# A change to a kernel

A Trainium2 kernel in raw Bass. Each change is traced through the code before it is run; then its result is given, and at the end why.

## The inputs

From the reference program:

~~~python
kernel_name = 'mk_xattn_ffn_d2_seqx_r8_f819a9'
~~~

The reference program's inputs, by name, type and shape:

~~~text
x: float32 [16, 128, 128]
ctx_1024: float32 [16, 77, 128]
fside_Bx16xSxS2_0: float32 [16, 16, 128, 77]
mask_Bx16xSxS2_bk0: bool [16, 16, 128, 77]
L0_xattn_Wq: float32 [1024, 128]
L0_xattn_Wk: float32 [1024, 128]
L0_xattn_Wv: float32 [1024, 128]
L0_xattn_Wo: float32 [128, 1024]
L0_xattn_bo: float32 [128]
L0_ffn_wqkv: float32 [2, 128, 1536]
L0_ffn_q_scale: float32 [2, 64]
L0_ffn_k_scale: float32 [2, 64]
L0_ffn_wo: float32 [2, 512, 128]
L0_ffn_ln_g: float32 [2, 128]
L0_ffn_ln_b: float32 [2, 128]
L0_ffn_w1: float32 [2, 128, 682]
L0_ffn_b1: float32 [2, 682]
L0_ffn_w2: float32 [2, 341, 128]
L0_ffn_b2: float32 [2, 128]
L1_xattn_Wq: float32 [128, 128]
L1_xattn_bq: float32 [128]
L1_xattn_Wk: float32 [128, 128]
L1_xattn_bk: float32 [128]
L1_xattn_Wv: float32 [128, 128]
L1_xattn_bv: float32 [128]
L1_xattn_Wo: float32 [128, 128]
L1_xattn_bo: float32 [128]
L1_ffn_clip_x: float32 [1]
L1_ffn_clip_down: float32 [1]
L1_ffn_w_gate: float32 [352, 128]
L1_ffn_w_up: float32 [352, 128]
L1_ffn_w_down: float32 [128, 352]
~~~

## The kernel

This version passes the check below. Parts that the changes do not touch are left out, as marked.

~~~python
from contextlib import ExitStack
import concourse.bass as bass
from concourse import mybir
ALU = mybir.AluOpType
ACT = mybir.ActivationFunctionType
AX = mybir.AxisListType
F32 = mybir.dt.float32
BF16 = mybir.dt.bfloat16
U8 = mybir.dt.uint8
MASKED = -1.0e30
LN_EPS = 1e-5
WINDOW = 64
QK_SCALE = 8.0
def has(k, count):
    return not isinstance(k, int) or 0 <= k < count
def need(eng, sem, value):
    if not isinstance(value, int) or value > 0:
        eng.wait_ge(sem, value)
def sweep(eng, body, first, last, steady, pairs):
    for k in range(first, steady):
        body(k, k % 2, k // 2)
    with eng.Fori(0, pairs) as p:
        for i in (steady, steady + 1):
            body(p * 2 + i, i % 2, p + i // 2)
    for k in range(steady + 2 * pairs, last + 1):
        body(k, k % 2, k // 2)
class Core:
    def __init__(self, nc, ctx, B, T, D, M):
        self.nc, self.sems = nc, []
        self.B, self.T, self.D, self.M = B, T, D, M
        self.x = self.sb(ctx, "x_all", [T, B, D])
        self.y = self.sb(ctx, "y_all", [T, B, D])
        self.hT = self.sb(ctx, "hT_all", [D, B, T])
        self.kT1 = self.sb(ctx, "kT1_all", [D, B, M])
        self.v1 = self.sb(ctx, "v1_all", [M, B, D])
        self.eye = self.sb(ctx, "eye", [128, 128])
        self.half = self.sb(ctx, "half", [128, 32])
        self.st = self.sb(ctx, "st_all", [T, B, 6])
        self.mv = self.sb(ctx, "mv_all", [T, B, 2])
        self.rs = self.sb(ctx, "rs_all", [T, B])
        self.bank = [ctx.enter_context(nc.psum_tensor(f"bank{i}", [128, 512], F32)) for i in range(8)]
    def sb(self, ctx, name, shape, dt=F32):
        return ctx.enter_context(self.nc.sbuf_tensor(name, shape, dt))
    def sem(self, name):
        self.sems.append(self.nc.alloc_semaphore(name=name))
        return self.sems[-1]
    def end_stage(self, ctx):
        self.nc.clear_and_free_semaphores(self.sems)
        self.sems = []
        self.nc.all_engine_barrier()
        ctx.close()
def on_rows(vector, rows):
    return bass.AP(vector.tensor, vector.offset, [[0, rows], *vector.ap])
def cross_attention_0(core, dram):
    nc, B, T, D, M = core.nc, core.B, core.T, core.D, core.M
    DK = 64
    H = dram["WqT0"].shape[1] // DK
    C = H // 2
    G = 4
    NG = H // G
    E = DK + 1
    SCALE = float(DK) ** 0.5
    x, y, hT, eye = core.x, core.y, core.hT, core.eye
    pj, ps, pt, pv = core.bank[0:2], core.bank[2:4], core.bank[4:6], core.bank[6:8]
    ctx = ExitStack()
    def sb(name, shape, dt=F32):
        return core.sb(ctx, "a_" + name, shape, dt)
    def sem(name):
        return core.sem("a_" + name)
    wq = sb("wq", [D, C, 128])
    wk = sb("wk", [D, C, 128])
    wv = sb("wv", [D, H * DK])
    wo = sb("wo", [128, C, D])
    bo = sb("bo", [T, D])
    wk1 = sb("wk1", [D, D])
    wv1 = sb("wv1", [D, D])
    bk1 = sb("bk1", [D, 1])
# ... lines 78 to 86 stand in the diff
    o = sb("o", [T, 2, H, DK])
    oT = sb("oT", [128, C, T])
    top = sb("top", [T, NG, G])
    rec = sb("rec", [T, 2, G])
    st = sb("st", [T, B, 6])
    mv = sb("mv", [T, B, 2])
    rs = sb("rs", [T, B])
    st1 = sb("st1", [T, 6])
    mv1 = sb("mv1", [T, 2])
    ve1 = sb("ve1", [T, 1])
    rs1 = sb("rs1", [T, 1])
    seen = sb("seen", [T, 2])
    x_loaded = sem("x_loaded")
    w_loaded = sem("w_loaded")
    unit_loaded = [sem("unit_loaded0"), sem("unit_loaded1")]
    filled = sem("filled")
    stats = sem("stats")
    varied = sem("varied")
    rooted = sem("rooted")
    normed = sem("normed")
    h_turned = sem("h_turned")
    hT_out = sem("hT_out")
# ... lines 109 to 115 stand in the diff
    s_gated = sem("s_gated")
    s_masked = sem("s_masked")
    s_topped = sem("s_topped")
    s_shifted = sem("s_shifted")
# ... lines 120 to 130 stand in the diff
        return k + 1, g + 2 - NG, 1 - par, hk + par
    with nc.Block() as block:
        @block.sync
        def _(sp):
            sp.dma_start(x[:, :, :], dram["x"].rearrange("b t d -> t b d")).then_inc(x_loaded, 16)
            sp.dma_start(eye[:, :], dram["eye"]).then_inc(x_loaded, 16)
            sp.dma_start(wk[:, :, :], dram["WkT0"].rearrange("d (c n) -> d c n", c=C)).then_inc(w_loaded, 16)
# ... lines 138 to 147 stand in the diff
            sp.dma_start(wv1[:, :], dram["Wv1"]).then_inc(w_loaded, 16)
            sp.dma_start(bk1[:, :], dram["bk1"].rearrange("(d a) -> d a", a=1)).then_inc(w_loaded, 16)
            sp.dma_start(bv1[:, :], on_rows(dram["bv1"], M)).then_inc(w_loaded, 16)
            sp.dma_start(wo[:, :, :], dram["WoT0"].rearrange("(c n) d -> n c d", c=C)).then_inc(w_loaded, 16)
            sp.dma_start(bo[:, :], on_rows(dram["bo0"], T)).then_inc(w_loaded, 16)
            load(1, 1, 0)
            sweep(sp, load, 2, B - 1, 2, (B - 2) // 2)
# ... lines 155 to 163 stand in the diff
            pool.wait_ge(w_loaded, 16 * NW)
# ... lines 165 to 173 stand in the diff
            for i in range(B // 4):
# ... lines 175 to 198 stand in the diff
                                                 ACT.Copy).then_inc(v_out, 1)
                    if has(k, B):
# ... lines 201 to 210 stand in the diff
            dve.wait_ge(x_loaded, 32)
            for b in range(B):
                nc.vector.bn_stats(st[:, b, :], x[:, b, :]).then_inc(stats, 1)
            for b in range(B):
                dve.wait_ge(stats, b + 1)
                nc.vector.bn_aggr(mv[:, b, :], st[:, b, :]).then_inc(stats, 1)
            dve.wait_ge(stats, 2 * B)
            nc.vector.tensor_scalar(mv[:, :, 1], mv[:, :, 1], LN_EPS, None, ALU.add).then_inc(varied, 1)
            dve.wait_ge(rooted, 1)
            for b in range(B):
                nc.vector.tensor_scalar(y[:, b, :], x[:, b, :], mv[:, b, 0:1], rs[:, b:b + 1],
                                        ALU.subtract, ALU.mult).then_inc(normed, 1)
            dve.wait_ge(w_loaded, 16 * NW)
            dve.wait_ge(bo_added, 1)
# ... lines 225 to 246 stand in the diff
                        if g_ == 0:
                            need(dve, o_turned, b_ * 2 - 2)
# ... lines 249 to 284 stand in the diff
            for b in range(B):
                if b % 4 == 0:
                    need(pe, hT_out, b // 4 - 1)
                pe.wait_ge(normed, b + 1)
                t = nc.tensor.transpose(pj[b // 4 % 2][:, b % 4 * T:b % 4 * T + T], y[:, b, :], eye[:, :])
                if b % 4 == 3:
# ... lines 291 to 364 stand in the diff
    nc, B, T, D = core.nc, core.B, core.T, core.D
    hT, pj = core.hT, core.bank[0:2]
    turned, out = core.sem(name + "_turned"), core.sem(name + "_out")
    lo, hi = slice(0, D // 2), slice(D // 2, D)
    def on_tensor(pe):
        for b in range(B):
            if b % 4 == 0:
                need(pe, out, b // 4 - 1)
            if made is not None:
                pe.wait_ge(made, b + 1)
            t = nc.tensor.transpose(pj[b // 4 % 2][:, b % 4 * T:b % 4 * T + T], src[:, b, :], core.eye[:, :])
            if b % 4 == 3:
                t.then_inc(turned, 1)
    def on_scalar(act):
        for i in range(B // 4):
            act.wait_ge(turned, i + 1)
            bank = pj[i % 2][:, :].rearrange("d (b t) -> d b t", t=T)
            if shifted:
                nc.scalar.activation(hT[lo, 4 * i:4 * i + 4, :], bank[lo, :, :], ACT.Copy)
                nc.scalar.activation(hT[hi, 4 * i:4 * i + 4, 1:T], bank[hi, :, 0:T - 1], ACT.Copy).then_inc(out, 1)
            else:
                nc.scalar.activation(hT[:, 4 * i:4 * i + 4, :], bank, ACT.Copy).then_inc(out, 1)
    return on_tensor, on_scalar, out
def local_attention(core, dram, layer):
    nc, B, T, D = core.nc, core.B, core.T, core.D
    DH = 64
    F = dram["wqkv"].shape[2] // 3
    H = F // DH
    C = H // 2
    G, NG = 4, H // 4
    E = DH + 1
    y, hT, eye = core.y, core.hT, core.eye
    b_oT, b_v, b_o, b_q, b_k, b_p = (core.bank[i] for i in (0, 1, 2, 3, 4, 7))
    b_s = core.bank[5:7]
    ctx = ExitStack()
    def sb(name, shape, dt=F32):
        return core.sb(ctx, f"b{layer}_{name}", shape, dt)
    def sem(name):
        return core.sem(f"b{layer}_{name}")
    w = sb("w", [D, 3 * F])
    wo = sb("wo", [128, C, D])
    cos = sb("cos", [T, 2, DH])
    sin = sb("sin", [T, 2, DH])
    gain = sb("gain", [T, 2, DH])
    ta = sb("ta", [T, 2, DH])
    tb = sb("tb", [T, 2, DH])
    far = sb("far", [T, T])
    farb = sb("farb", [T, G, T], BF16)
    eyeb = sb("eyeb", [T, T], BF16)
    hs = sb("hs", [D, 2, T])
    raw = sb("raw", [T, 2, 2, H, DH])
    sq = sb("sq", [T, 2, H, DH])
    ss = sb("ss", [T, 2, 2, H])
    ri = sb("ri", [T, 2, 2, H])
    rot = sb("rot", [T, 2, 2, H, DH])
    tmp = sb("tmp", [T, 2, H, DH])
    v = sb("v", [T, 2, H, E])
    qT = sb("qT", [128, C, T])
    kz = sb("kz", [128, C, 2, T])
    p = sb("p", [T, NG, G, T])
    pT = sb("pT", [T, NG, G, T])
    top = sb("top", [T, NG, G])
    rec = sb("rec", [T, NG, G])
    o = sb("o", [T, 2, H, DH])
    oT = sb("oT", [128, C, T])
    loaded = sem("loaded")
    filled = sem("filled")
# ... lines 432 to 435 left out
    q_full, k_full, v_full = sem("q_full"), sem("k_full"), sem("v_full")
    qk_out, v_out = sem("qk_out"), sem("v_out")
# ... lines 438 to 441 left out
    s_full, s_topped, s_shifted, p_made = sem("s_full"), sem("s_topped"), sem("s_shifted"), sem("p_made")
    p_turned, pT_out = sem("p_turned"), sem("pT_out")
    o_full, o_summed, o_out = sem("o_full"), sem("o_summed"), sem("o_out")
    o_turned, oT_out = sem("o_turned"), sem("oT_out")
    out_full, y_made = sem("out_full"), sem("y_made")
    NL = 6
    STEPS = dict(first=-1, last=B + 1, steady=3, pairs=(B - 6) // 2)
    with nc.Block() as block:
        @block.sync
        def _(sp):
            sp.dma_start(w[:, :], dram["wqkv"][layer, :, :]).then_inc(loaded, 16)
            sp.dma_start(cos[:, :, :], dram["cos"]).then_inc(loaded, 16)
            sp.dma_start(sin[:, :, :], dram["sin"]).then_inc(loaded, 16)
            sp.dma_start(gain[:, :, :], on_rows(dram["qk_gain"][layer, :, :], T)).then_inc(loaded, 16)
            sp.dma_start(far[:, :], dram["far"]).then_inc(loaded, 16)
            sp.dma_start(wo[:, :, :], dram["wo"][layer, :, :].rearrange("(c n) d -> n c d", c=C)).then_inc(loaded, 16)
        @block.gpsimd
        def _(pool):
            nc.gpsimd.memset(hT[D // 2:D, :, 0:1], 0.0).then_inc(filled, 1)
            pool.wait_ge(filled, 1)
            nc.gpsimd.memset(v[:, :, :, DH:E], 1.0).then_inc(filled, 1)
            nc.gpsimd.memset(kz[:, :, :, :], 0.0).then_inc(filled, 1)
            pool.wait_ge(tables, 3)
            def body(k, par, hk):
# ... lines 466 to 468 left out
                for i in range(2):
                    pool.wait_ge(qk_out, n * 2 + (i + 1))
                    need(pool, both_made, k * 2 + (i + 1))
                    for r in range(2):
                        at, of = slice(32 * r, 32 * r + 32), slice(32 - 32 * r, 64 - 32 * r)
                        m = nc.gpsimd.tensor_tensor(tmp[:, i, :, at], raw[:, other, i, :, of],
                                                    tb[:, i, at].unsqueeze(1).to_broadcast([T, H, 32]), ALU.mult)
                    m.then_inc(sin_made, 1)
                    if i == 0:
                        pool.wait_ge(bounded, n + 1)
                        nc.gpsimd.tensor_tensor(ri[:, other, :, :], ss[:, other, :, :],
                                                core.half[:, 0:2 * H].rearrange("t (i h) -> t i h", i=2),
                                                ALU.pow).then_inc(rooted, 1)
                    pool.wait_ge(cos_made, n * 2 + (i + 1))
                    pool.wait_ge(sin_made, n * 2 + (i + 1))
                    nc.gpsimd.tensor_tensor(rot[:, other, i, :, :], rot[:, other, i, :, :], tmp[:, i, :, :],
                                            ALU.add).then_inc(both_made, 1)
                    pool.wait_ge(both_made, n * 2 + (i + 1))
                    pool.wait_ge(rooted, n + 1)
                    nc.gpsimd.tensor_tensor(rot[:, other, i, :, :], rot[:, other, i, :, :],
                                            ri[:, other, i, :].unsqueeze(2).to_broadcast([T, H, DH]),
                                            ALU.mult).then_inc(rot_made, 1)
            sweep(pool, body, **STEPS)
        @block.scalar
        def _(act):
            act.wait_ge(filled, 3)
            turn_act(act)
            def body(k, par, hk):
                n, other = k + 1, 1 - par
                if has(n, B):
                    for i, (bank, full) in enumerate(((b_q, q_full), (b_k, k_full))):
# ... lines 500 to 502 left out
                        nc.scalar.activation(raw[:, other, i, :, :].rearrange("t h d -> t (h d)"), bank[:, :],
                                             ACT.Copy).then_inc(qk_out, 1)
# ... lines 505 to 507 left out
                for g in range(NG):
                    if has(k - 1, B):
                        act.wait_ge(p_turned, (k - 1) * NG + (g + 1))
                        need(act, o_full, (k - 2) * NG + (g + 1) if not isinstance(k, int) or k >= 2 else 0)
                        nc.scalar.activation(pT[:, g, :, :].rearrange("t h q -> t (h q)"), b_p[:, :],
                                             ACT.Copy).then_inc(pT_out, 1)
                    if g == 0 and has(k, B):
                        act.wait_ge(k_turned, k + 1)
                        for r in range(2):
                            rows = slice(64 * r, 64 * r + 64)
                            nc.scalar.activation(kz[rows, :, r, :], b_k[rows, :].rearrange("a (c t) -> a c t", t=T),
                                                 ACT.Copy).then_inc(kz_out, 1)
                for g in range(NG):
                    if has(k, B):
                        act.wait_ge(s_shifted, k * NG + (g + 1))
                        nc.scalar.activation(p[:, g, :, :], p[:, g, :, :], ACT.Exp).then_inc(p_made, 1)
                if has(n, B):
                    act.wait_ge(v_full, n + 1)
                    need(act, o_full, k * NG)
                    nc.scalar.activation(v[:, other, :, 0:DH], b_v[:, :].rearrange("t (h d) -> t h d", d=DH),
                                         ACT.Copy).then_inc(v_out, 1)
            sweep(act, body, **STEPS)
        @block.vector
        def _(dve):
            dve.wait_ge(loaded, 16 * NL)
            nc.vector.tensor_tensor(ta[:, :, :], cos[:, :, :], gain[:, :, :], ALU.mult).then_inc(tables, 1)
            for r in range(2):
                at, of = slice(32 * r, 32 * r + 32), slice(32 - 32 * r, 64 - 32 * r)
                nc.vector.tensor_tensor(tb[:, :, at], sin[:, :, at], gain[:, :, of], ALU.mult).then_inc(tables, 1)
            for i in range(G):
                nc.vector.tensor_copy(farb[:, i, :], far[:, :]).then_inc(farb_made, 1)
            nc.vector.tensor_copy(eyeb[:, :], eye[:, :]).then_inc(farb_made, 1)
            dve.wait_ge(tables, 3)
            dve.wait_ge(hT_out, B // 4)
            def stage(n, place):
                need(dve, v_full, n - 1)
                nc.vector.tensor_scalar(hs[:, place, :], hT[:, n, :], 1.0, None, ALU.mult).then_inc(h_staged, 1)
            stage(0, 0)
            def body(k, par, hk):
                n, other = k + 1, 1 - par
                if has(k, B):
                    dve.wait_ge(q_turned, k + 1)
                    nc.vector.tensor_copy(qT[:, :, :].rearrange("a c t -> a (c t)"), b_q[:, :]).then_inc(qT_out, 1)
                if has(k - 2, B):
                    dve.wait_ge(o_turned, k - 1)
                    nc.vector.tensor_copy(oT[:, :, :].rearrange("a c t -> a (c t)"), b_oT[:, :]).then_inc(oT_out, 1)
                if has(n, B):
                    for i in range(2):
                        dve.wait_ge(qk_out, n * 2 + (i + 1))
                        need(dve, q_turned if i == 0 else k_turned, n - 2 if not isinstance(k, int) or k > 1 else 0)
                        nc.vector.tensor_tensor(rot[:, other, i, :, :], raw[:, other, i, :, :],
                                                ta[:, i, :].unsqueeze(1).to_broadcast([T, H, DH]),
                                                ALU.mult).then_inc(cos_made, 1)
                    dve.wait_ge(squared, n + 1)
                    need(dve, rooted, n - 1)
                    nc.vector.tensor_reduce(ss[:, other, :, :], sq[:, :, :, :], AX.X, ALU.add).then_inc(summed, 1)
                    dve.wait_ge(summed, n + 1)
                    nc.vector.tensor_scalar(ss[:, other, :, :], ss[:, other, :, :], 1e-24, None, ALU.max).then_inc(bounded, 1)
                for g in range(NG):
                    if has(k, B):
                        dve.wait_ge(s_full, k * NG + (g + 1))
                        s = b_s[g][:, :].rearrange("t (h m) -> t h m", m=T)
                        nc.vector.tensor_reduce(top[:, g, :], s, AX.X, ALU.max).then_inc(s_topped, 1)
                        dve.wait_ge(s_topped, k * NG + (g + 1))
                        need(dve, p_turned, (k - 1) * NG + (g + 1))
                        nc.vector.tensor_tensor(p[:, g, :, :], s, top[:, g, :].unsqueeze(2).to_broadcast([T, G, T]),
                                                ALU.subtract).then_inc(s_shifted, 1)
                    if has(k - 1, B):
                        dve.wait_ge(o_full, (k - 1) * NG + (g + 1))
                        if g == 0:
                            need(dve, o_turned, k - 2)
                        src = b_o[:, 0:G * E].rearrange("t (h e) -> t h e", e=E)
                        nc.vector.reciprocal(rec[:, g, :], src[:, :, DH]).then_inc(o_summed, 1)
                        dve.wait_ge(o_summed, (k - 1) * NG + (g + 1))
                        nc.vector.tensor_tensor(o[:, other, g * G:g * G + G, :], src[:, :, 0:DH],
                                                rec[:, g, :].unsqueeze(2).to_broadcast([T, G, DH]),
                                                ALU.mult).then_inc(o_out, 1)
                    if g == 0 and has(k - 2, B):
                        dve.wait_ge(out_full, k - 1)
                        nc.vector.tensor_tensor(y[:, k - 2, :], y[:, k - 2, :], b_oT[:, 0:D], ALU.add).then_inc(y_made, 1)
                if has(k + 2, B) and isinstance(k, int) or not isinstance(k, int):
                    stage(k + 2, par)
            sweep(dve, body, **STEPS)
        @block.tensor
        def _(pe):
# ... lines 593 to 595 left out
            pe.wait_ge(farb_made, G + 1)
            def body(k, par, hk):
                n, other = k + 1, 1 - par
                if has(n, B):
                    for i, (bank, out, was, full) in enumerate(((b_q, qT_out, n - 1, q_full), (b_k, kz_out, k * 2, k_full),
                                                                (b_v, v_out, n, v_full))):
# ... lines 602 to 613 left out
                def turn_p(g):
                    pe.wait_ge(p_made, (k - 1) * NG + (g + 1))
# ... lines 616 to 618 left out
                    m.then_inc(p_turned, 1)
                def scores(g):
# ... lines 621 to 630 left out
                    m.then_inc(s_full, 1)
                def apply_p(g):
                    pe.wait_ge(pT_out, (k - 1) * NG + (g + 1))
                    pe.wait_ge(v_out, k)
# ... lines 635 to 648 left out
                if has(k - 2, B):
                    pe.wait_ge(o_out, (k - 1) * NG)
# ... lines 651 to 654 left out
                    m.then_inc(o_turned, 1)
# ... lines 656 to 660 left out
                if has(k - 2, B):
                    pe.wait_ge(oT_out, k - 1)
                    for c in range(C):
                        m = nc.tensor.matmul(b_oT[:, 0:D], oT[:, c, :], wo[:, c, :], start=(c == 0), stop=(c == C - 1))
                    m.then_inc(out_full, 1)
# ... lines 666 to 671 left out
def local_ffn(core, dram, layer):
    nc, T, D = core.nc, core.T, core.D
    J = 2
    U = core.B // J
    N = J * T
# ... lines 677 to 680 left out
    y, eye = core.y, core.eye
    b_sh, b_hT, b_g, b_a, b_out = core.bank[0], core.bank[1], core.bank[2:4], core.bank[4:6], core.bank[6]
    ctx = ExitStack()
    def sb(name, shape, dt=F32):
        return core.sb(ctx, f"c{layer}_{name}", shape, dt)
    def sem(name):
        return core.sem(f"c{layer}_{name}")
# ... lines 688 to 694 left out
    hT = sb("hT", [D, 2, N])
# ... lines 696 to 700 left out
    seen = sb("seen", [T, 2])
# ... lines 702 to 706 left out
    out_full, out_added, y_made = sem("out_full"), sem("out_added"), sem("y_made")
    NL = 5 + 3 * CH
    STEPS = dict(first=-1, last=U, steady=2, pairs=(U - 4) // 2)
    def chunk(bank, c):
        return bank[c // 2][0:sizes[c], c % 2 * N:c % 2 * N + N]
    with nc.Block() as block:
        @block.sync
        def _(sp):
            count = [0]
            def load(out, src):
                sp.dma_start(out, src).then_inc(loaded, 16)
# ... lines 718 to 730 left out
        def _(pool):
            def body(k, par, hk):
                n = k + 1
                if has(n, U):
                    pool.wait_ge(varied, n + 1)
                    nc.gpsimd.tensor_tensor(rs[:, :], mv[:, :, 1], core.half[:, 0:J], ALU.pow).then_inc(rooted, 1)
            sweep(pool, body, **STEPS)
        @block.scalar
        def _(act):
            act.wait_ge(loaded, 16 * NL)
            def body(k, par, hk):
# ... lines 742 to 749 left out
                if has(n, U):
                    act.wait_ge(turned, n + 1)
                    nc.scalar.activation(hT[:, other, :], b_hT[:, 0:N], ACT.Identity, bias=lb[:, :],
                                         scale=lg[:, 0:1]).then_inc(hT_out, 1)
            sweep(act, body, **STEPS)
        @block.vector
        def _(dve):
            dve.wait_ge(loaded, 16 * NL)
            def body(k, par, hk):
                n, other = k + 1, 1 - par
                if has(n, U):
                    need(dve, turned, k if not isinstance(k, int) or k > 0 else 0)
                    nc.vector.tensor_scalar(s[:, other, :, 0:D // 2], y[:, bass.ds(n * J, J), 0:D // 2], 1.0, None,
                                            ALU.mult).then_inc(low_made, 1)
# ... lines 764 to 778 left out
                    nc.vector.tensor_scalar(mv[:, :, 1], mv[:, :, 1], LN_EPS, None, ALU.add).then_inc(varied, 1)
# ... lines 780 to 784 left out
                if has(k, U):
                    for c in range(CH):
# ... lines 787 to 791 left out
                        nc.vector.scalar_tensor_tensor(hh[0:sizes[c], c, :], chunk(b_a, c), b1a[0:sizes[c], c:c + 1],
                                                       gl[0:sizes[c], c, :], ALU.add, ALU.mult).then_inc(h_made, 1)
                if has(k - 1, U):
                    dve.wait_ge(out_full, k)
                    at = y[:, bass.ds((k - 1) * J, J), :]
                    nc.vector.tensor_tensor(at, at, b_out[:, 0:J * D].rearrange("t (j d) -> t j d", j=J),
                                            ALU.add).then_inc(out_added, 1)
                    dve.wait_ge(out_added, k)
                    nc.vector.tensor_tensor(at, at, b2[:, :].unsqueeze(1).to_broadcast([T, J, D]), ALU.add).then_inc(y_made, 1)
            sweep(dve, body, **STEPS)
        @block.tensor
        def _(pe):
# ... lines 804 to 834 left out
def norm_stream(core, name, y_into_x=False):
    nc, B, D = core.nc, core.B, core.D
# ... lines 837 to 861 left out
def cross_attention_1(core, dram):
    nc, B, T, D, M = core.nc, core.B, core.T, core.D, core.M
    J = 2
    U = B // J
    SCALE = float(D) ** -0.5
    x, y, hT, eye = core.x, core.y, core.hT, core.eye
    b_q, b_s, b_pT, b_o, b_oT, b_out = core.bank[2:8]
    ctx = ExitStack()
    def sb(name, shape, dt=F32):
        return core.sb(ctx, "d_" + name, shape, dt)
    def sem(name):
        return core.sem("d_" + name)
    wq, wo = sb("wq", [D, D]), sb("wo", [D, D])
    bq, bo = sb("bq", [D, 1]), sb("bo", [T, D])
    qT = sb("qT", [D, 2, J, T])
    top = sb("top", [T, J])
# ... lines 878 to 883 left out
    oT = sb("oT", [D, J, T])
# ... lines 885 to 888 left out
    q_full, q_out = sem("q_full"), sem("q_out")
    s_full, s_topped, s_low, p_made = sem("s_full"), sem("s_topped"), sem("s_low"), sem("p_made")
    p_turned, pT_out = sem("p_turned"), sem("pT_out")
    o_full, o_summed, o_out = sem("o_full"), sem("o_summed"), sem("o_out")
    o_turned, oT_out = sem("o_turned"), sem("oT_out")
    out_full, x_made = sem("out_full"), sem("x_made")
    NL = 4
    STEPS = dict(first=-1, last=U + 1, steady=3, pairs=(U - 4) // 2)
    with nc.Block() as block:
        @block.sync
        def _(sp):
# ... lines 900 to 904 left out
        def _(pool):
# ... lines 906 to 911 left out
        def _(act):
# ... lines 913 to 934 left out
        def _(dve):
# ... lines 936 to 963 left out
        def _(pe):
# ... lines 965 to 1003 left out
def quantised_ffn(core, dram, out):
    nc, B, T, D = core.nc, core.B, core.T, core.D
# ... lines 1006 to 1009 left out
    N = B * T // NT
# ... lines 1011 to 1013 left out
    x, y, hT, eye = core.x, core.y, core.hT, core.eye
# ... lines 1015 to 1017 left out
    def sb(name, shape, dt=F32):
        return core.sb(ctx, "e_" + name, shape, dt)
    def sem(name):
        return core.sem("e_" + name)
# ... lines 1022 to 1045 left out
    loaded, filled, w_steps, w_turned, w_out = sem("loaded"), sem("filled"), sem("w_steps"), sem("w_turned"), sem("w_out")
# ... lines 1047 to 1053 left out
    out_full, out_scaled, out_made = sem("out_full"), sem("out_scaled"), sem("out_made")
# ... lines 1055 to 1058 left out
    def piece(i):
        t, c = divmod(i, CH)
        return c, slice(0, sizes[c]), slice(t * N, t * N + N)
    NP = CH * NT
    with nc.Block() as block:
        @block.sync
        def _(sp):
# ... lines 1066 to 1079 left out
        def _(pool):
# ... lines 1081 to 1097 left out
            for i in range(NP):
                c, rows, cols = piece(i)
# ... lines 1100 to 1102 left out
        def _(act):
# ... lines 1104 to 1110 left out
            for i in range(NP):
                c, rows, cols = piece(i)
# ... lines 1113 to 1116 left out
            for i in range(NP):
                c, rows, cols = piece(i)
# ... lines 1119 to 1121 left out
        def _(dve):
# ... lines 1123 to 1167 left out
            for i in range(NP):
                c, rows, cols = piece(i)
# ... lines 1170 to 1183 left out
            for i in range(NP):
                c, rows, cols = piece(i)
# ... lines 1186 to 1196 left out
        def _(pe):
# ... lines 1198 to 1212 left out
            for i in range(NP):
                c, rows, cols = piece(i)
# ... lines 1215 to 1229 left out
def program(nc, dram, out):
    B, T, D = dram["x"].shape
    M = dram["ctxT"].shape[2]
    with ExitStack() as ctx:
        core = Core(nc, ctx, B, T, D, M)
# ... lines 1235 to 1240 left out
def layout(inputs):
# ... lines 1242 to 1244 left out
    B, T, D = arr("x").shape
    M = arr("ctx_1024").shape[1]
    H = arr("fside_Bx16xSxS2_0").shape[1]
    DH = arr("L0_ffn_q_scale").shape[1]
# ... lines 1249 to 1295 left out
def kernel(**inputs):
# ... lines 1297 to 1301 left out
    dram = {k[3:]: nc.dram_tensor(k, a.shape, mybir.dt.from_np(a.dtype), kind="ExternalInput").ap()
# ... lines 1303 to 1307 left out
~~~

## The check

Each version is built for the chip and then run in the instruction-level simulator with its race detector on. The run must end, and the outputs must be finite and agree with the reference within bounds. A version can fail by a data race, a semaphore race, a deadlock, NaN or inf, wrong values, a read of memory that it has not written, or a refusal by the build. The simulator fills memory that was never written with NaN and refuses most reads of bytes that still belong to an earlier tile.

## Change 1, to the kernel above

~~~diff
--- before.py
+++ after.py
@@ -78,9 +78,9 @@
     bv1 = sb("bv1", [M, D])
     ctxT = sb("ctxT", [D, 2, M])
     gate = sb("gate", [T, 2, H, M])
-    mask = sb("mask", [T, 2, H * M], U8)
+    mask = sb("mask", [T, 2, H, M], U8)
     qT = sb("qT", [128, 2, C, T])
-    kz = sb("kz", [128, 2, C, 2, M])
+    kT = sb("kT", [128, 2, C, M])
     v = sb("v", [M, 2, H, E])
     p = sb("p", [T, NG, G, M])
     pT = sb("pT", [M, 2, G, T])
@@ -109,7 +109,6 @@
     bo_added = sem("bo_added")
     q_full, q_out = sem("q_full"), sem("q_out")
     k_full, k_out = sem("k_full"), sem("k_out")
-    k_half = sem("k_half")
     v_full, v_out = sem("v_full"), sem("v_out")
     kv1_full, kv1_out = sem("kv1_full"), sem("kv1_out")
     s_full = sem("s_full")
@@ -120,11 +119,15 @@
     p_made = sem("p_made")
     p_turned, pT_out = sem("p_turned"), sem("pT_out")
     o_full, o_summed, o_out = sem("o_full"), sem("o_summed"), sem("o_out")
-    o_turned, oT_out = sem("o_turned"), sem("oT_out")
+    o_turned, oT_out = sem("o_turned"), [sem("oT_lo_out"), sem("oT_hi_out")]
     out_full, x_made = sem("out_full"), sem("x_made")
     x_stats, x_mean, x_var, x_root, y_made = sem("x_stats"), sem("x_mean"), sem("x_var"), sem("x_root"), sem("y_made")
     NW = 9
-    STEPS = dict(first=-1, last=B, steady=2, pairs=(B - 4) // 2)
+    STEPS = dict(first=-1, last=B + 1, steady=2, pairs=(B - 4) // 2)
+    KT1 = slice(G * E, G * E + M)
+    ROW = slice(512 - D, 512)
+    def heads(g):
+        return slice(2 * G * (g // 2) + g % 2, 2 * G * (g // 2 + 1), 2)
     def ahead(k, par, hk, g):
         if g + 2 < NG:
             return k, g + 2, par, hk
@@ -138,10 +141,9 @@
             sp.dma_start(wq[:, :, :], dram["WqT0"].rearrange("d (c n) -> d c n", c=C)).then_inc(w_loaded, 16)
             def load(k, par, hk):
                 need(sp, s_masked, (k - 1) * NG)
-                need(sp, kv1_full, k - 1)
                 sp.dma_start(ctxT[:, par, :], dram["ctxT"][k, :, :]).then_inc(unit_loaded[par], 16)
                 sp.dma_start(gate[:, par, :, :], dram["gate"][k, :, :, :]).then_inc(unit_loaded[par], 16)
-                sp.dma_start(mask[:, par, :], dram["mask"][k, :, :]).then_inc(unit_loaded[par], 16)
+                sp.dma_start(mask[:, par, :, :].rearrange("t h m -> t (h m)"), dram["mask"][k, :, :]).then_inc(unit_loaded[par], 16)
             load(0, 0, 0)
             sp.dma_start(wv[:, :], dram["WvT0"]).then_inc(w_loaded, 16)
             sp.dma_start(wk1[:, :], dram["Wk1"]).then_inc(w_loaded, 16)
@@ -155,9 +157,8 @@
         @block.gpsimd
         def _(pool):
             nc.gpsimd.memset(core.half[:, :], -0.5).then_inc(filled, 1)
-            nc.gpsimd.memset(kz[:, :, :, :, :], 0.0).then_inc(filled, 1)
             nc.gpsimd.memset(v[:, :, :, :], 1.0).then_inc(filled, 1)
-            pool.wait_ge(filled, 3)
+            pool.wait_ge(filled, 2)
             pool.wait_ge(varied, 1)
             nc.gpsimd.tensor_tensor(rs[:, :], mv[:, :, 1], core.half[:, 0:B], ALU.pow).then_inc(rooted, 1)
             pool.wait_ge(normed, B)
@@ -165,9 +166,16 @@
             nc.gpsimd.tensor_tensor(x[:, :, :], x[:, :, :], bo[:, :].unsqueeze(1).to_broadcast([T, B, D]),
                                     ALU.add).then_inc(bo_added, 1)
             def body(k, par, hk):
-                if has(k - 1, B):
-                    pool.wait_ge(x_var, k)
-                    nc.gpsimd.tensor_tensor(rs1[:, :], ve1[:, :], core.half[:, 0:1], ALU.pow).then_inc(x_root, 1)
+                for g in range(NG):
+                    b, gg, _, _ = ahead(k, par, hk, g)
+                    if has(b, B):
+                        pool.wait_ge(s_topped, b * NG + (gg + 1))
+                        nc.gpsimd.tensor_tensor(p[:, gg, :, :], p[:, gg, :, :],
+                                                top[:, gg, :].unsqueeze(2).to_broadcast([T, G, M]),
+                                                ALU.subtract).then_inc(s_shifted, 1)
+                    if g == 1 and has(k - 2, B):
+                        pool.wait_ge(x_var, k - 1)
+                        nc.gpsimd.tensor_tensor(rs1[:, :], ve1[:, :], core.half[:, 0:1], ALU.pow).then_inc(x_root, 1)
             sweep(pool, body, **STEPS)
         @block.scalar
         def _(act):
@@ -175,24 +183,29 @@
                 act.wait_ge(h_turned, i + 1)
                 nc.scalar.activation(hT[:, 4 * i:4 * i + 4, :].rearrange("d b t -> d (b t)"), pj[i % 2][:, :],
                                      ACT.Copy).then_inc(hT_out, 1)
-            act.wait_ge(filled, 3)
+            act.wait_ge(filled, 2)
             def body(k, par, hk):
                 n, other = k + 1, 1 - par
                 for g in range(NG):
-                    if g == 1 and has(n, B):
-                        for i in range(2):
+                    b, gg = (k, g + 1) if g + 1 < NG else (n, 0)
+                    if has(b, B):
+                        act.wait_ge(s_shifted, b * NG + (gg + 1))
+                        nc.scalar.activation(p[:, gg, :, :], p[:, gg, :, :], ACT.Exp, scale=SCALE).then_inc(p_made, 1)
+                    for i in range(2):
+                        four = slice(4 * i, 4 * i + 4)
+                        if g == 0 and has(n, B):
                             act.wait_ge(q_full, n * 2 + (i + 1))
-                            nc.scalar.activation(qT[:, other, 4 * i:4 * i + 4, :].rearrange("a c t -> a (c t)"),
-                                                 pj[i][:, :], ACT.Copy).then_inc(q_out, 1)
-                        for i in range(2):
+                            nc.scalar.activation(qT[:, other, four, :].rearrange("a c t -> a (c t)"), pj[i][:, :],
+                                                 ACT.Copy).then_inc(q_out, 1)
+                        if g == 1 and has(n, B):
                             act.wait_ge(k_full, n * 2 + (i + 1))
-                            for r in range(2):
-                                rows = slice(64 * r, 64 * r + 64)
-                                nc.scalar.activation(kz[rows, other, 4 * i:4 * i + 4, r, :],
-                                                     pj[i][rows, 0:4 * M].rearrange("a (c m) -> a c m", m=M),
-                                                     ACT.Copy).then_inc(k_out, 1)
-                    if g == 3 and has(n, B):
-                        for i in range(2):
+                            nc.scalar.activation(kT[:, other, four, :].rearrange("a c m -> a (c m)"),
+                                                 pj[i][:, 0:4 * M], ACT.Copy).then_inc(k_out, 1)
+                        if g == 2 and i == 0 and has(k - 1, B):
+                            act.wait_ge(o_turned, (k - 1) * 2 + 1)
+                            nc.scalar.activation(oT[:, four, :].rearrange("a c t -> a (c t)"), pj[i][:, :],
+                                                 ACT.Copy).then_inc(oT_out[0], 1)
+                        if g == 3 and has(n, B):
                             act.wait_ge(v_full, n * 2 + (i + 1))
                             nc.scalar.activation(v[:, other, 8 * i:8 * i + 8, 0:DK],
                                                  pj[i][0:M, :].rearrange("m (h d) -> m h d", d=DK),
@@ -201,10 +214,6 @@
                         act.wait_ge(p_turned, k * NG + (g + 1))
                         nc.scalar.activation(pT[:, g % 2, :, :].rearrange("m g t -> m (g t)"), pt[g % 2][0:M, :],
                                              ACT.Copy).then_inc(pT_out, 1)
-                    b, gg, _, _ = ahead(k, par, hk, g)
-                    if has(b, B):
-                        act.wait_ge(s_shifted, b * NG + (gg + 1))
-                        nc.scalar.activation(p[:, gg, :, :], p[:, gg, :, :], ACT.Exp, scale=SCALE).then_inc(p_made, 1)
             sweep(act, body, **STEPS)
         @block.vector
         def _(dve):
@@ -225,22 +234,6 @@
             def body(k, par, hk):
                 n, other = k + 1, 1 - par
                 for g in range(NG):
-                    b, gg, bp, hb = ahead(k, par, hk, g)
-                    if has(b, B):
-                        dve.wait_ge(unit_loaded[bp], hb * 48 + 48)
-                        need(dve, p_turned, b * NG + (gg + 1 - NG))
-                        dve.wait_ge(s_full, b * NG + (gg + 1))
-                        nc.vector.tensor_tensor(p[:, gg, :, :], ps[gg % 2][:, 0:G * M].rearrange("t (h m) -> t h m", m=M),
-                                                gate[:, bp, gg * G:gg * G + G, :], ALU.mult).then_inc(s_gated, 1)
-                        dve.wait_ge(s_gated, b * NG + (gg + 1))
-                        flat = p[:, gg, :, :].rearrange("t h m -> t (h m)")
-                        nc.vector.scalar_tensor_tensor(flat, mask[:, bp, gg * G * M:(gg + 1) * G * M], MASKED, flat,
-                                                       ALU.mult, ALU.add).then_inc(s_masked, 1)
-                    if g == 3 and has(k - 1, B):
-                        for i in range(2):
-                            dve.wait_ge(o_turned, (k - 1) * 2 + (i + 1))
-                            nc.vector.tensor_copy(oT[:, 4 * i:4 * i + 4, :].rearrange("a c t -> a (c t)"),
-                                                  pj[i][:, :]).then_inc(oT_out, 1)
                     b_, g_, op = (k, g - 2, par) if g >= 2 else (k - 1, g + 2, other)
                     if has(b_, B):
                         dve.wait_ge(o_full, b_ * NG + (g_ + 1))
@@ -249,36 +242,49 @@
                         src = pv[g_ % 2][:, 0:G * E].rearrange("t (h e) -> t h e", e=E)
                         nc.vector.reciprocal(rec[:, g_ % 2, :], src[:, :, DK]).then_inc(o_summed, 1)
                         dve.wait_ge(o_summed, b_ * NG + (g_ + 1))
-                        nc.vector.tensor_tensor(o[:, op, g_ * G:g_ * G + G, :], src[:, :, 0:DK],
+                        nc.vector.tensor_tensor(o[:, op, heads(g_), :], src[:, :, 0:DK],
                                                 rec[:, g_ % 2, :].unsqueeze(2).to_broadcast([T, G, DK]),
                                                 ALU.mult).then_inc(o_out, 1)
+                    if g == 3 and has(n, B):
+                        dve.wait_ge(kv1_full, n + 1)
+                        nc.vector.tensor_scalar(core.kT1[:, n, :], pv[1][:, KT1], bk1[:, 0:1], None, ALU.add)
+                        nc.vector.tensor_tensor(core.v1[:, n, :], pv[1][0:M, ROW], bv1[:, :],
+                                                ALU.add).then_inc(kv1_out, 1)
+                    if g == 0 and has(k - 2, B):
+                        dve.wait_ge(out_full, k - 1)
+                        nc.vector.tensor_tensor(x[:, k - 2, :], x[:, k - 2, :], pv[0][:, ROW], ALU.add).then_inc(x_made, 1)
+                    if g == 1 and has(k - 2, B):
+                        dve.wait_ge(x_stats, k - 1)
+                        nc.vector.tensor_copy(seen[:, 1:2], st1[:, 0:1])
+                        nc.vector.bn_aggr(mv1[:, :], st1[:, :]).then_inc(x_mean, 1)
+                    b, gg, bp, hb = ahead(k, par, hk, g)
+                    if has(b, B):
+                        dve.wait_ge(unit_loaded[bp], hb * 48 + 48)
+                        need(dve, p_turned, b * NG + (gg + 1 - NG))
+                        dve.wait_ge(s_full, b * NG + (gg + 1))
+                        nc.vector.tensor_tensor(p[:, gg, :, :], ps[gg % 2][:, 0:G * M].rearrange("t (h m) -> t h m", m=M),
+                                                gate[:, bp, heads(gg), :], ALU.mult).then_inc(s_gated, 1)
+                    if g == 0 and has(k - 2, B):
+                        dve.wait_ge(x_made, k - 1)
+                        nc.vector.tensor_copy(seen[:, 0:1], eye[:, 0:1])
+                        nc.vector.bn_stats(st1[:, :], x[:, k - 2, :]).then_inc(x_stats, 1)
+                    if g == 1 and has(k - 2, B):
+                        dve.wait_ge(x_mean, k - 1)
+                        nc.vector.tensor_scalar(ve1[:, :], mv1[:, 1:2], LN_EPS, None, ALU.add).then_inc(x_var, 1)
+                    if has(b, B):
+                        dve.wait_ge(s_gated, b * NG + (gg + 1))
+                        nc.vector.scalar_tensor_tensor(p[:, gg, :, :], mask[:, bp, heads(gg), :], MASKED, p[:, gg, :, :],
+                                                       ALU.mult, ALU.add).then_inc(s_masked, 1)
+                    if g == 2 and has(k - 2, B):
+                        dve.wait_ge(x_root, k - 1)
+                        nc.vector.tensor_scalar(y[:, k - 2, :], x[:, k - 2, :], mv1[:, 0:1], rs1[:, 0:1],
+                                                ALU.subtract, ALU.mult).then_inc(y_made, 1)
+                    if g == 2 and has(k - 1, B):
+                        dve.wait_ge(o_turned, k * 2)
+                        nc.vector.tensor_copy(oT[:, 4:8, :].rearrange("a c t -> a (c t)"), pj[1][:, :]).then_inc(oT_out[1], 1)
                     if has(b, B):
                         dve.wait_ge(s_masked, b * NG + (gg + 1))
                         nc.vector.tensor_reduce(top[:, gg, :], p[:, gg, :, :], AX.X, ALU.max).then_inc(s_topped, 1)
-                        dve.wait_ge(s_topped, b * NG + (gg + 1))
-                        nc.vector.tensor_tensor(p[:, gg, :, :], p[:, gg, :, :],
-                                                top[:, gg, :].unsqueeze(2).to_broadcast([T, G, M]),
-                                                ALU.subtract).then_inc(s_shifted, 1)
-                    if g == 3 and has(n, B):
-                        dve.wait_ge(kv1_full, n + 1)
-                        nc.vector.tensor_scalar(core.kT1[:, n, :], pj[0][:, 0:M], bk1[:, 0:1], None, ALU.add)
-                        nc.vector.tensor_tensor(core.v1[:, n, :], pj[0][0:M, 128:128 + D], bv1[:, :],
-                                                ALU.add).then_inc(kv1_out, 1)
-                    if g == 3 and has(k - 1, B):
-                        b = k - 1
-                        dve.wait_ge(out_full, b + 1)
-                        nc.vector.tensor_tensor(x[:, b, :], x[:, b, :], pj[1][:, 0:D], ALU.add).then_inc(x_made, 1)
-                        dve.wait_ge(x_made, b + 1)
-                        nc.vector.tensor_copy(seen[:, 0:1], eye[:, 0:1])
-                        nc.vector.bn_stats(st1[:, :], x[:, b, :]).then_inc(x_stats, 1)
-                        dve.wait_ge(x_stats, b + 1)
-                        nc.vector.tensor_copy(seen[:, 1:2], st1[:, 0:1])
-                        nc.vector.bn_aggr(mv1[:, :], st1[:, :]).then_inc(x_mean, 1)
-                        dve.wait_ge(x_mean, b + 1)
-                        nc.vector.tensor_scalar(ve1[:, :], mv1[:, 1:2], LN_EPS, None, ALU.add).then_inc(x_var, 1)
-                        dve.wait_ge(x_root, b + 1)
-                        nc.vector.tensor_scalar(y[:, b, :], x[:, b, :], mv1[:, 0:1], rs1[:, 0:1],
-                                                ALU.subtract, ALU.mult).then_inc(y_made, 1)
             sweep(dve, body, **STEPS)
         @block.tensor
         def _(pe):
@@ -291,74 +297,88 @@
                     t.then_inc(h_turned, 1)
             pe.wait_ge(hT_out, B // 4)
             pe.wait_ge(w_loaded, 16 * NW)
+            def piece(k, par, hk, g, i):
+                n, other = k + 1, 1 - par
+                if g == 0 and has(n, B):
+                    need(pe, v_out, k * 2 + (i + 1))
+                    for c in range(4):
+                        m = nc.tensor.matmul(pj[i][:, c * T:c * T + T], wq[:, 4 * i + c, :], hT[:, n, :])
+                    m.then_inc(q_full, 1)
+                if g == 1 and has(n, B):
+                    if i == 0:
+                        pe.wait_ge(unit_loaded[other], (hk + par) * 48 + 48)
+                    pe.wait_ge(q_out, n * 2 + (i + 1))
+                    for c in range(4):
+                        m = nc.tensor.matmul(pj[i][:, c * M:c * M + M], wk[:, 4 * i + c, :], ctxT[:, other, :])
+                    m.then_inc(k_full, 1)
+                if g == 2 and has(k - 1, B):
+                    if has(n, B):
+                        pe.wait_ge(k_out, n * 2 + (i + 1))
+                    else:
+                        pe.wait_ge(v_out, B * 2)
+                        need(pe, oT_out[i], k - 1)
+                    if i == 0:
+                        pe.wait_ge(o_out, k * NG)
+                    for c in range(4 * i, 4 * i + 4):
+                        m = nc.tensor.transpose(pj[i][:, c % 4 * T:c % 4 * T + T],
+                                                o[:, other, 2 * c:2 * c + 2, :].rearrange("t h d -> t (h d)"), eye[:, :])
+                    m.then_inc(o_turned, 1)
+                if g == 3 and has(n, B):
+                    if has(k - 1, B):
+                        pe.wait_ge(oT_out[i], k)
+                    else:
+                        pe.wait_ge(k_out, n * 2 + (i + 1))
+                    m = nc.tensor.matmul(pj[i][0:M, :], ctxT[:, other, :], wv[:, i * 512:i * 512 + 512])
+                    m.then_inc(v_full, 1)
             def body(k, par, hk):
                 n, other = k + 1, 1 - par
                 for g in range(NG):
-                    if g == 1 and has(n, B):
-                        pe.wait_ge(unit_loaded[other], (hk + par) * 48 + 48)
-                        for i in range(2):
-                            need(pe, *((kv1_out, n) if i == 0 else (x_made, n - 2)))
-                            for c in range(4):
-                                m = nc.tensor.matmul(pj[i][:, c * T:c * T + T], wq[:, 4 * i + c, :], hT[:, n, :])
-                            m.then_inc(q_full, 1)
-                        for i in range(2):
-                            pe.wait_ge(q_out, n * 2 + (i + 1))
-                            for c in range(4):
-                                m = nc.tensor.matmul(pj[i][:, c * M:c * M + M], wk[:, 4 * i + c, :], ctxT[:, other, :])
-                            m.then_inc(k_full, 1)
+                    piece(k, par, hk, g, 0)
                     b, gg, bp, _ = ahead(k, par, hk, g)
                     if has(b, B):
                         need(pe, s_gated, b * NG + (gg - 1))
                         if g == 2:
-                            pe.wait_ge(k_out, b * 4 + 4)
+                            pe.wait_ge(q_out, b * 2 + 2)
+                            pe.wait_ge(k_out, b * 2 + 2)
                         for i in range(G):
-                            h = gg * G + i
-                            m = nc.tensor.matmul(ps[gg % 2][:, i * M:i * M + M], qT[:, bp, h // 2, :],
-                                                 kz[:, bp, h // 2, h % 2, :])
+                            h = heads(gg).start + 2 * i
+                            rows = slice(h % 2 * DK, h % 2 * DK + DK)
+                            m = nc.tensor.matmul(ps[gg % 2][:, i * M:i * M + M], qT[rows, bp, h // 2, :],
+                                                 kT[rows, bp, h // 2, :])
                         m.then_inc(s_full, 1)
-                    if g == 3 and has(n, B):
-                        for i in range(2):
-                            if has(k - 1, B):
-                                pe.wait_ge(oT_out, (k - 1) * 2 + (i + 1))
-                            m = nc.tensor.matmul(pj[i][0:M, :], ctxT[:, other, :], wv[:, i * 512:i * 512 + 512])
-                            m.then_inc(v_full, 1)
+                    piece(k, par, hk, g, 1)
                     if has(k, B):
                         pe.wait_ge(p_made, k * NG + (g + 1))
                         need(pe, pT_out, k * NG + (g - 1))
                         for i in range(G):
                             m = nc.tensor.transpose(pt[g % 2][0:M, i * T:i * T + T], p[:, g, i, :], eye[:, :])
                         m.then_inc(p_turned, 1)
-                    if g == 3 and has(n, B):
-                        pe.wait_ge(v_out, n * 2 + 2)
-                        nc.tensor.matmul(pj[0][:, 0:M], wk1[:, :], ctxT[:, other, :])
-                        m = nc.tensor.matmul(pj[0][0:M, 128:128 + D], ctxT[:, other, :], wv1[:, :])
+                    b_, g_, bp_ = (k, g - 1, par) if g else (k - 1, NG - 1, other)
+                    need(pe, o_out, b_ * NG + (g_ - 1))
+                    if g == 2 and has(n, B):
+                        need(pe, kv1_out, n)
+                        nc.tensor.matmul(pv[1][:, KT1], wk1[:, :], ctxT[:, other, :])
+                        m = nc.tensor.matmul(pv[1][0:M, ROW], ctxT[:, other, :], wv1[:, :])
                         m.then_inc(kv1_full, 1)
-                    b_, g_, bp_ = (k, g - 1, par) if g else (k - 1, NG - 1, other)
+                    if g == 3 and has(k - 1, B):
+                        pe.wait_ge(oT_out[0], k)
+                        pe.wait_ge(oT_out[1], k)
+                        need(pe, x_made, k - 1)
+                        for c in range(C):
+                            m = nc.tensor.matmul(pv[0][:, ROW], oT[:, c, :], wo[:, c, :], start=(c == 0), stop=(c == C - 1))
+                        m.then_inc(out_full, 1)
                     if has(b_, B):
                         pe.wait_ge(pT_out, b_ * NG + (g_ + 1))
-                        pe.wait_ge(v_out, b_ * 2 + 2)
-                        need(pe, o_out, b_ * NG + (g_ - 1))
+                        if g == 1:
+                            pe.wait_ge(v_out, b_ * 2 + 2)
+                        if g == 0 and has(k, B):
+                            pe.wait_ge(kv1_out, k + 1)
+                        if g_ % 2 == 0:
+                            need(pe, x_made, k - 1 if g_ == 0 else k - 2)
                         for i in range(G):
                             m = nc.tensor.matmul(pv[g_ % 2][:, i * E:i * E + E], pT[:, g_ % 2, i, :],
-                                                 v[:, bp_, g_ * G + i, :])
+                                                 v[:, bp_, heads(g_).start + 2 * i, :])
                         m.then_inc(o_full, 1)
-                    if g == 2 and has(k - 1, B):
-                        if has(n, B):
-                            pe.wait_ge(k_out, n * 4 + 4)
-                        else:
-                            pe.wait_ge(kv1_out, B)
-                            pe.wait_ge(x_made, k - 1)
-                        pe.wait_ge(o_out, k * NG)
-                        for c in range(C):
-                            m = nc.tensor.transpose(pj[c // 4][:, c % 4 * T:c % 4 * T + T],
-                                                    o[:, other, 2 * c:2 * c + 2, :].rearrange("t h d -> t (h d)"), eye[:, :])
-                            if c % 4 == 3:
-                                m.then_inc(o_turned, 1)
-                    if g == 3 and has(k - 1, B):
-                        pe.wait_ge(oT_out, k * 2)
-                        for c in range(C):
-                            m = nc.tensor.matmul(pj[1][:, 0:D], oT[:, c, :], wo[:, c, :], start=(c == 0), stop=(c == C - 1))
-                        m.then_inc(out_full, 1)
             sweep(pe, body, **STEPS)
     core.end_stage(ctx)
 def turn_stream(core, name, src, shifted, made=None):
~~~

### Trace

1. The diff, hunk by hunk.
   - SBUF: `mask` becomes `[T, 2, H, M]`, and `kz` becomes `kT [128, 2, C, M]`, half its size.
   - Semaphores: `k_half` goes, and `oT_out` splits into a pair.
   - Constants: `last` grows from B to B + 1. `KT1`, `ROW` and `heads(g)` are new.
   - SP: the `kv1_full` wait before a unit load goes.
   - Pool: the memset of `kz` goes, `filled` now ends at 2, and Pool takes the max subtraction (`s_shifted`).
   - Act: exp moves to the front, `kT` is copied whole, and one half of `oT` is copied here.
   - DVE: the order changes; kv1 is read from `pv[1]` and the output projection from `pv[0]`.
   - PE: `piece` splits the `pj` work; kv1 and out go to `pv`; the `o_out` waits move.

2. Sizes. `wv` is used in two slices of 512, so H = 16, C = 8, NG = 4 and E = 65. A full bank is copied into `hT[:, 4*i:4*i+4, :]`, so D = T = 128. `KT1` starts at 260 and `ROW` is 384:512. They are disjoint for M up to 124. The `0:M` row slices suggest an M below 128.

3. `heads(g)`. g=0 gives slice(0,8,2) = 0,2,4,6; g=1 gives 1,3,5,7; g=2 gives 8,10,12,14; g=3 gives slice(9,16,2) = 9,11,13,15. Scores, gate, mask, v and o all use the same list. `rows` is 0:64 for even h and 64:128 for odd h, in both `qT` and `kT`, so no zeroed padding is needed. Both operands start at the same legal partition.

4. Unit loads. Does dropping `kv1_full` let `ctxT[:, par]` be overwritten too early? Load k waits `s_masked` at 4(k-1), which covers every mask of unit k-2. The last of these follows scores (k-2, 3), issued by PE in trip k-2 at g=1. The kv1 and v matmuls of unit k-2 were issued in trip k-3, and the Trainium skill states that matmuls complete in program order. The reads are over before the load.

5. Pool subtraction. `p` and `top` are both in SBUF, legal for GpSimd. Pool waits `s_topped` 4b+gg+1. Act then waits `s_shifted`, PE waits `p_made`, and the next gate write waits `p_turned`. The chain closes for both `p` and `top`.

6. Bank `pv[1]`. In trip k, g=2, kv1 is written after `o_out` >= 4k, when (k-1, 3) has been read, and after `kv1_out` >= n. Then (k, 1) is written by the same engine. DVE at g=3 waits `o_full` 4k+2, which follows both writes, and reads both. The next write, (k, 3) in trip k+1 at g=0, waits `o_out` >= 4k+2 and `kv1_out` >= k+2. No PE write overlaps a DVE read.

7. Bank `pv[0]`. In trip k, g=3, out(k-1) is written after `o_out` >= 4k+1 and `x_made` >= k-1. Then (k, 2) is written. DVE in trip k+1, g=0 waits `o_full` 4k+3 and `out_full` k, then reads both. The write of (k+1, 0) waits `o_out` >= 4k+3 and `x_made` >= k. Ordered in the steady trips.

8. Banks `pj`. q waits v_out 2k+i+1, k waits q_out, the o transpose waits k_out, and v waits `oT_out[i]` >= k. In trip 0 there is no o transpose, and v waits k_out instead. In trip B-1 there is no q or k, and the transpose waits v_out 2B plus `oT_out[i]` >= B-2. The copies by Act (bank 0) and DVE (bank 1) each signal their own semaphore. This holds.

9. The last trips. `sweep` runs plain integers from `steady + 2*pairs` = 2 + (B-4) = B-2 to `last` = B+1. So k = B and k = B+1 run for every engine, and `need` turns any positive integer into a real wait. Is every wait in those trips still reachable? On PE, two lines now stand outside any `has`:
   `b_, g_, bp_ = (k, g - 1, par) if g else (k - 1, NG - 1, other)`
   `need(pe, o_out, b_ * NG + (g_ - 1))`
   Before the change this wait lay inside `if has(b_, B):`.

10. How many increments `o_out` gets. DVE has one line with `.then_inc(o_out, 1)`, under `if has(b_, B):`, with (b_, g_) = (k-1, 2), (k-1, 3), (k, 0), (k, 1). Over all trips that is once per pair with 0 <= b_ < B, so 4B in total. Nothing else printed increments it.

11. PE in trip k = B. g=0: b_ = B-1, g_ = 3, value 4(B-1)+2 = 4B-2, reached. g=1: b_ = B, g_ = 0, value 4B-1, reached. g=2: b_ = B, g_ = 1, value 4B, reached once DVE has finished (B-1, 3) in its trip B at g=1. g=3: b_ = B, g_ = 2, value 4B + 1. With B = 8, for example, that is a wait for 33 on a semaphore that stops at 32. The wait stands before `if g == 3 and has(k - 1, B):`, so PE never issues out(B-1).

12. Can anything release it? DVE in trip B+1, g=0 has k-2 = B-1 and waits `out_full` >= B, which only that blocked matmul can give. Pool then waits `x_var`, and the block never ends. Trip B+1 on PE would ask for 4B+3, 4B+4 and more, equally out of reach. No clear or other increment of `o_out` occurs before `end_stage`.

13. Weighing. The places in steps 3 to 8 close, so no race or unwritten read is seen ahead of the tail. The wait for 4B + 1 is certain on every schedule and does not depend on timing. The forecast is that the tensor queue stops in trip B at g=3, with Vector and Pool stuck behind it: a deadlock.

Verdict before the run: it deadlocks (chance of passing: 3 in 100).

### Result

The version deadlocked.

~~~text
DeadlockException: Deadlock detected!
simulate(): machine quiescent with 13 timeline(s) still parked — deadlock:
  The program has branches, so an instruction said to be still to come may never run.
  Core 0: PE is stuck at I-1915 (EventSemaphore, just before kernel.py:368): a_o_out (Sem130) is 64 and must be >= 65. Everything found on this core that adds to it has run; DVE I-1036 (TensorTensor, kernel.py:245) is the last in program order.
  Core 0: ACT is stuck at I-1935 (EventSemaphore, just after kernel.py:206): barrier_Pool_Activation_PE_DVE_SP_release (Sem97) is 0 and must be >= 1. PL I-1944 (EventSemaphore, just before kernel.py:48) would add 4, but comes 4 ins
~~~

## Trying a fix

Step 11 found it. The message's `a_o_out` at 64, needing 65, is step 10's total 4B and step 11's 4B + 1, so B = 16. The hoisted `need` wants its `has(b_, B)` condition back, while staying ahead of the projections.

~~~diff
--- before.py
+++ after.py
@@ -355,5 +355,6 @@
                         m.then_inc(p_turned, 1)
                     b_, g_, bp_ = (k, g - 1, par) if g else (k - 1, NG - 1, other)
-                    need(pe, o_out, b_ * NG + (g_ - 1))
+                    if has(b_, B):
+                        need(pe, o_out, b_ * NG + (g_ - 1))
                     if g == 2 and has(n, B):
                         need(pe, kv1_out, n)
~~~

No wait on `o_out` now asks for more than 4B - 2 at this line, and the register trips keep theirs. In trip B the output projection loses it, but `piece` at g=2 already waited for `o_out` >= 4B, so `pv[0]` has been read. Trip B+1 then gets its `out_full`, `x_var` and `x_root`. The remaining risk is a fault in those last trips or in later stages, which the deadlock hid. Chance of passing: 88 in 100.

The patched version passed the check.

The pass confirms that restoring the condition lets the last output matmul issue and the stage end; the patched version was not run on a chip. The patch cures the fault: it removes only the waits whose `b_` is past the last unit. It gives up no part of the change: kv1 and the earlier output projections keep their wait.

## Why change 1 failed

The deciding rule is code arithmetic: a wait may not exceed the total of its increments. Before the change `if has(b_, B):` held both this wait and the matmuls that it guarded, so PE waited on `o_out` only for units that exist, as DVE increments it. A chip would hang too, since the Trainium skill's page on debugging hangs names unsatisfiable semaphore waits as a cause; not run there.

The trace in hindsight. Steps 9 to 11 decided the case and hold in what they say of PE and `o_out`. Step 9 is false in "k = B and k = B+1 run for every engine": SP's `sweep(sp, load, 2, B - 1, 2, (B - 2) // 2)` ends at B - 1. Step 12 is incomplete in "would ask for 4B+3, 4B+4 and more": trip B + 1 starts at 4B + 2 at g = 0, then 4B + 3, 4B + 4 and 4B + 5. Neither alters the finding. Step 2 left M open; the patched version's pass is consistent with steps 3 to 8 finding no fault.

To carry over. When a wait's value is computed from loop indices and the loop has drain trips, above all where the wait is moved out of its range guard, evaluate it at the last trips that reach it and compare it with the total that the increments of its semaphore can add before it.
